# Score bound for the softmax: half-row reduction, scaling and offset moved onto the Vector engine

A Trainium2 kernel in raw Bass, reviewed for correctness before it was run.

## The reference

~~~python
import numpy as np
import jax
import jax.numpy as jnp
def _softmax(x, axis=-1):
    return jax.nn.softmax(x, axis=axis)
def _gelu(x):
    return jax.nn.gelu(x, approximate=True)
def _silu(x):
    return jax.nn.silu(x)
def _sigmoid(x):
    return jax.nn.sigmoid(x)
def _layernorm(x, axis=-1, eps=1e-05):
    m = jnp.mean(x, axis=axis, keepdims=True)
    v = jnp.var(x, axis=axis, keepdims=True)
    return (x - m) / jnp.sqrt(v + eps)
def _scatter_add(tgt, idx, src, axis=0):
    return tgt.at[idx].add(src)
def _segment_sum(src, seg, n):
    return jax.ops.segment_sum(src, seg, n)
kernel_name = 'mk_seq_postln_d1_jaxref_r4_bf6818'
def setup_inputs(seed: int=0):
    np.random.seed(seed)
    _w = jnp.asarray
    def _L0_attn_setup():
        import jax, jax.numpy as jnp
        import numpy as np
        DIM = 256
        HEADS = 16
        HEAD_DIM = DIM // HEADS
        SCALE = HEAD_DIM ** (-0.5)
        def apply_rope(x, theta=10000.0):
            n, d = (x.shape[2], x.shape[3])
            seq = jnp.arange(n, dtype=jnp.float32)
            inv = 1.0 / theta ** (jnp.arange(0, d, 2, dtype=jnp.float32) / d)
            freqs = seq[:, None] * inv[None, :]
            cos = jnp.cos(freqs)[None, None]
            sin = jnp.sin(freqs)[None, None]
            x1, x2 = jnp.split(x, 2, axis=-1)
            return jnp.concatenate([x1 * cos - x2 * sin, x1 * sin + x2 * cos], axis=-1)
        key = jax.random.key(seed)
        ks = jax.random.split(key, 7)
        s = DIM ** (-0.5)
        return {'x': jax.random.normal(ks[0], (2, 512, DIM), dtype=jnp.float32), 'Wqkv': jax.random.normal(ks[1], (3 * DIM, DIM), dtype=jnp.float32) * s, 'bqkv': jax.random.normal(ks[2], (3 * DIM,), dtype=jnp.float32) * 0.02, 'Wpre': jax.random.normal(ks[3], (HEADS, HEADS), dtype=jnp.float32) * HEADS ** (-0.5), 'Wpost': jax.random.normal(ks[4], (HEADS, HEADS), dtype=jnp.float32) * HEADS ** (-0.5), 'Wout': jax.random.normal(ks[5], (DIM, DIM), dtype=jnp.float32) * s, 'bout': jax.random.normal(ks[6], (DIM,), dtype=jnp.float32) * 0.02}
    _L0_attn_in = _L0_attn_setup()
    def _L0_ffn_setup():
        import jax, jax.numpy as jnp
        import numpy as np
        LN_EPS = 1e-05
        NORM_EPS = 1e-12
        def _layernorm(x, gamma, beta):
            mu = x.mean(axis=-1, keepdims=True)
            var = ((x - mu) ** 2).mean(axis=-1, keepdims=True)
            return (x - mu) * jax.lax.rsqrt(var + LN_EPS) * gamma + beta
        def _l2norm(x, axis):
            n = jnp.sqrt((x ** 2).sum(axis=axis, keepdims=True))
            return x / jnp.maximum(n, NORM_EPS)
        key = jax.random.key(seed)
        ks = jax.random.split(key, 4)
        B, N, D, E, S, H = (64, 64, 256, 16, 16, 64)
        x = jax.random.normal(ks[0], (B, N, D), dtype=jnp.float32)
        mu = jax.random.normal(ks[1], (D, E, S), dtype=jnp.float32) / np.sqrt(D)
        w1 = jax.random.normal(ks[2], (E, D, H), dtype=jnp.float32) * np.sqrt(2.0 / D)
        w2 = jax.random.normal(ks[3], (E, H, D), dtype=jnp.float32) * np.sqrt(2.0 / (H + D))
        return {'x': x, 'ln_gamma': jnp.ones((D,), jnp.float32), 'ln_beta': jnp.zeros((D,), jnp.float32), 'mu': mu, 'scale': jnp.ones((1,), jnp.float32), 'w1': w1, 'b1': jnp.zeros((E, H), jnp.float32), 'w2': w2, 'b2': jnp.zeros((E, D), jnp.float32)}
    _L0_ffn_in = _L0_ffn_setup()
    _d = {'L0_attn_x': _L0_attn_in['x'], 'L0_attn_Wqkv': _L0_attn_in['Wqkv'], 'L0_attn_bqkv': _L0_attn_in['bqkv'], 'L0_attn_Wpre': _L0_attn_in['Wpre'], 'L0_attn_Wpost': _L0_attn_in['Wpost'], 'L0_attn_Wout': _L0_attn_in['Wout'], 'L0_attn_bout': _L0_attn_in['bout'], 'L0_ffn_ln_gamma': _L0_ffn_in['ln_gamma'], 'L0_ffn_ln_beta': _L0_ffn_in['ln_beta'], 'L0_ffn_mu': _L0_ffn_in['mu'], 'L0_ffn_scale': _L0_ffn_in['scale'], 'L0_ffn_w1': _L0_ffn_in['w1'], 'L0_ffn_b1': _L0_ffn_in['b1'], 'L0_ffn_w2': _L0_ffn_in['w2'], 'L0_ffn_b2': _L0_ffn_in['b2']}
    _x0 = _d['L0_attn_x']
    _d['L0_attn_x'] = jax.random.normal(jax.random.fold_in(jax.random.key(seed), 1), (4, 2048, 256), dtype=_x0.dtype)
    del _x0
    return _d
def reference(L0_attn_x, L0_attn_Wqkv, L0_attn_bqkv, L0_attn_Wpre, L0_attn_Wpost, L0_attn_Wout, L0_attn_bout, L0_ffn_ln_gamma, L0_ffn_ln_beta, L0_ffn_mu, L0_ffn_scale, L0_ffn_w1, L0_ffn_b1, L0_ffn_w2, L0_ffn_b2):
    def _L0_attn_ref(x, Wqkv, bqkv, Wpre, Wpost, Wout, bout):
        import jax, jax.numpy as jnp
        import numpy as np
        DIM = 256
        HEADS = 16
        HEAD_DIM = DIM // HEADS
        SCALE = HEAD_DIM ** (-0.5)
        def apply_rope(x, theta=10000.0):
            n, d = (x.shape[2], x.shape[3])
            seq = jnp.arange(n, dtype=jnp.float32)
            inv = 1.0 / theta ** (jnp.arange(0, d, 2, dtype=jnp.float32) / d)
            freqs = seq[:, None] * inv[None, :]
            cos = jnp.cos(freqs)[None, None]
            sin = jnp.sin(freqs)[None, None]
            x1, x2 = jnp.split(x, 2, axis=-1)
            return jnp.concatenate([x1 * cos - x2 * sin, x1 * sin + x2 * cos], axis=-1)
        b, n, _ = x.shape
        qkv = x @ Wqkv.T + bqkv
        q, k, v = jnp.split(qkv, 3, axis=-1)
        reshape = lambda t: t.reshape(b, n, HEADS, HEAD_DIM).transpose(0, 2, 1, 3)
        q, k, v = (reshape(q), reshape(k), reshape(v))
        q = apply_rope(q)
        k = apply_rope(k)
        logits = jnp.einsum('bhid,bhjd->bhij', q, k) * SCALE
        logits = jnp.einsum('bhij,gh->bgij', logits, Wpre)
        attn = jax.nn.softmax(logits, axis=-1)
        attn = jnp.einsum('bhij,gh->bgij', attn, Wpost)
        out = jnp.einsum('bhij,bhjd->bhid', attn, v)
        out = out.transpose(0, 2, 1, 3).reshape(b, n, DIM)
        return out @ Wout.T + bout
    def _L0_ffn_ref(x, ln_gamma, ln_beta, mu, scale, w1, b1, w2, b2):
        import jax, jax.numpy as jnp
        import numpy as np
        LN_EPS = 1e-05
        NORM_EPS = 1e-12
        def _layernorm(x, gamma, beta):
            mu = x.mean(axis=-1, keepdims=True)
            var = ((x - mu) ** 2).mean(axis=-1, keepdims=True)
            return (x - mu) * jax.lax.rsqrt(var + LN_EPS) * gamma + beta
        def _l2norm(x, axis):
            n = jnp.sqrt((x ** 2).sum(axis=axis, keepdims=True))
            return x / jnp.maximum(n, NORM_EPS)
        B, N, D = x.shape
        _, E, S = mu.shape
        xn = _layernorm(x, ln_gamma, ln_beta)
        x_unit = _l2norm(xn, axis=-1)
        mu_unit = _l2norm(mu, axis=0)
        logits = jnp.einsum('bnd,des->bnes', x_unit * scale, mu_unit)
        dispatch = jax.nn.softmax(logits, axis=1)
        combine = jax.nn.softmax(logits.reshape(B, N, E * S), axis=-1).reshape(B, N, E, S)
        slot_in = jnp.einsum('bnd,bnes->besd', xn, dispatch)
        h = jax.nn.gelu(jnp.einsum('besd,edh->besh', slot_in, w1) + b1[None, :, None, :], approximate=False)
        slot_out = jnp.einsum('besh,ehd->besd', h, w2) + b2[None, :, None, :]
        out = jnp.einsum('besd,bnes->bnd', slot_out, combine)
        return out
    x = L0_attn_x
    x = _layernorm(x + _L0_attn_ref(x, L0_attn_Wqkv, L0_attn_bqkv, L0_attn_Wpre, L0_attn_Wpost, L0_attn_Wout, L0_attn_bout), axis=-1)
    x = _layernorm(x + _L0_ffn_ref(x, L0_ffn_ln_gamma, L0_ffn_ln_beta, L0_ffn_mu, L0_ffn_scale, L0_ffn_w1, L0_ffn_b1, L0_ffn_w2, L0_ffn_b2), axis=-1)
    return x
_drawn_inputs = setup_inputs
def setup_inputs(seed=0):
    import zlib
    import numpy as np
    out = dict(_drawn_inputs(seed))
    spreads = {'L0_ffn_ln_gamma': (1.0, 0.6),
     'L0_ffn_ln_beta': (0.0, 0.726),
     'L0_ffn_b1': (0.0, 0.8),
     'L0_ffn_b2': (0.0, 0.318)}
    factors = {'L0_attn_bqkv': 3.563,
     'L0_attn_bout': 2.7,
     'L0_ffn_mu': 8.0,
     'L0_ffn_w1': 4.74,
     'L0_ffn_w2': 3.887}
    for name, (base, spread) in spreads.items():
        noise = np.random.default_rng([zlib.crc32(name.encode()), seed]).standard_normal(out[name].shape)
        drawn = base * np.exp(spread * noise) if base else spread * noise
        out[name] = jnp.asarray(drawn.astype(out[name].dtype))
    for name, factor in factors.items():
        out[name] = (out[name] * factor).astype(out[name].dtype)
    return out
~~~

## The kernel before

This version passed the check below.

Parts that the change does not touch are left out, as marked.

~~~python
from contextlib import ExitStack
import math
import concourse.bass as bass
from concourse import mybir
import numpy as np
F32 = mybir.dt.float32
F32R = mybir.dt.float32r
F16 = mybir.dt.float16
I32 = mybir.dt.int32
ALU = mybir.AluOpType
ACT = mybir.ActivationFunctionType
X = mybir.AxisListType.X
P = 128
B, N, DIM = 4, 2048, 256
H, HD = 16, 16
HALF = HD // 2
KT = DIM // P
QI = P // H
HQ = QI // 2
HP = P // 2
TI = 16
NIT = N // (TI * QI)
TG = 8
GI = TG * QI
JT = N // P
NC = 4
CW = N // NC
JC = JT // NC
JH = JT // 2
LC = 3
NL = LC * CW
N2 = N // 2
GQ = H // 4
E, S, HID = 16, 16, 64
ES = E * S
EP = E // 2
PSCALE = 1024.0
LIFT = 14
RLIFT = 24
MDROP = PSCALE * 2.0 ** -RLIFT
ASCALE, KSCALE = 256.0, 16.0
SSCALE = 1.0 / (ASCALE * KSCALE)
LN_EPS = 1e-5
NORM_EPS2 = 1e-24
MAGIC = 1597463007.0
LOW = -3.0e38
NEWTON = 3
FIRST = dict(bias=1, y=4, residual=10, root1=(11, 4))
LATER = dict(norm=2, root2=(3, 4), turn_u=5, logits=6, keep=10, weigh=10, combine=10, turn_c=11)
LATER_END = dict(norm=2, root2=(3, 2), turn_u=6, logits=7, keep=8, weigh=8, combine=8, turn_c=9)
WHOLE = dict(bias=1, y=4, residual=5, root1=(6, 2), norm=11, root2=(12, 2), turn_u=13, logits=14, keep=15,
# ... lines 52 to 58 left out
def seq_layer(nc, x, xT, wqk, wv, bqk, bv, wpre, wpost, imask, wout, bout, gamma, beta, mu, scale,
              w1, b1, w2, b2, cos_t, sin_t, ident_d, out):
    ctx = ExitStack()
    with ctx:
        def sb(name, shape, dt=F32):
            return ctx.enter_context(nc.sbuf_tensor(name, shape, dt))
        def sem(name):
            return ctx.enter_context(nc.semaphore(name))
        d_x1 = nc.dram_tensor("d_x1", (B, NIT, P, DIM), F32).ap()
        d_xn = nc.dram_tensor("d_xn", (B, NIT, P, DIM), F32).ap()
        d_lg = nc.dram_tensor("d_lg", (B, NIT, P, ES), F32).ap()
        d_ct = nc.dram_tensor("d_ct", (B, NIT, P, KT, P), F32).ap()
        big = sb("big", [P, JT * H * GI])
        PT = big[:, :].bitcast(F16).rearrange("p (j g s i) -> p j g s i", j=JT, g=H, s=2)
        KH = sb("KH", [P, KT, N], F16)
        KL = sb("KL", [P, KT, N], F16)
        V = sb("V", [P, JT, H, 2, HD], F16)
        Q = sb("Q", [P, KT, N])
        AH = sb("AH", [P, TG, KT, P], F16)
        AL = sb("AL", [P, TG, KT, P], F16)
# ... lines 79 to 84 left out
        rt = sb("rt", [P, HP])
        wpre_s = sb("wpre_s", [P, H])
        wpre_q = sb("wpre_q", [P, H])
        wpost_s = sb("wpost_s", [P, H])
        imask_s = sb("imask_s", [P, QI])
        bqk_s = sb("bqk_s", [P, 4])
        bv_s = sb("bv_s", [P, DIM])
        wout_s = sb("wout_s", [P, GQ, DIM])
        bout_s = sb("bout_s", [P, DIM])
        gamma_s = sb("gamma_s", [P, DIM])
        beta_s = sb("beta_s", [P, DIM])
        scale_s = sb("scale_s", [P, 1])
        mu_s = sb("mu_s", [P, KT, ES])
        ident = sb("ident", [P, P])
        ones = sb("ones", [P, P])
        top = sb("top", [P, 2, 2])
        nb = sb("nb", [P, 2, 2])
        sums = sb("sums", [P, 2, 2])
        nm = sb("nm", [P, 2])
        ff = sb("ff", [P, 2, 2])
        ws = sb("ws", [P, 2, 2])
        rc = sb("rc", [P, 2])
        tot = sb("tot", [P, 2])
        rr = sb("rr", [P, 2, 2])
        rp = sb("rp", [P, 2, HP])
        ot = sb("ot", [P, GQ, P])
        xr = sb("xr", [P, DIM])
        xb = sb("xb", [P, DIM])
        t1 = sb("t1", [P, DIM])
        x1 = sb("x1", [P, DIM])
        xn = sb("xn", [P, DIM])
# ... lines 116 to 152 left out
        XN = part(JT * (DIM + 1)).rearrange("p (r d) -> p r d", r=JT)
        LG = pr[:, :, :].rearrange("p a n -> p (a n)").rearrange("p (r e) -> p r e", r=JT)
        CT = part(JT * ES).rearrange("p (r e) -> p r e", r=JT)
        MB = part(ES)
# ... lines 157 to 159 left out
        SO = part(KT * DIM).rearrange("p (k d) -> p k d", k=KT)
        HB = part(EP * S).rearrange("p (a s) -> p a s", a=EP)
# ... lines 162 to 169 left out
        psS = ctx.enter_context(nc.psum_tensor("psS", [P, NC, CW], F32))
        psP = ctx.enter_context(nc.psum_tensor("psP", [P, 2, CW], F32))
        psO = ctx.enter_context(nc.psum_tensor("psO", [P, CW], F32))
        psM = ctx.enter_context(nc.psum_tensor("psM", [P, CW], F32))
# ... lines 174 to 177 left out
        s_w = sem("s_w")
        s_xT = [sem("s_xT0"), sem("s_xT1")]
        s_qk = sem("s_qk")
        s_raw = sem("s_raw")
        s_v = sem("s_v")
        s_vc = sem("s_vc")
        s_vh = sem("s_vh")
        s_vl = sem("s_vl")
        s_rk = sem("s_rk")
        s_kh = sem("s_kh")
        s_rq = sem("s_rq")
        s_er = sem("s_er")
        s_kp = sem("s_kp")
        s_A = sem("s_A")
        s_S = sem("s_S")
        s_mx = sem("s_mx")
        s_exp = sem("s_exp")
        s_nb = sem("s_nb")
        s_nm = sem("s_nm")
        s_ws = sem("s_ws")
        s_f = sem("s_f")
        s_tot = sem("s_tot")
        s_rec = sem("s_rec")
        s_r0 = sem("s_r0")
        s_rh = sem("s_rh")
        s_rp = sem("s_rp")
        s_rl = sem("s_rl")
        s_ph = sem("s_ph")
        s_pl = sem("s_pl")
        s_plg = sem("s_plg")
        s_D = sem("s_D")
# ... lines 209 to 223 left out
        s_xuTc = sem("s_xuTc")
        s_L = sem("s_L")
        s_Lc = sem("s_Lc")
        s_nrm = sem("s_nrm")
        s_E = sem("s_E")
        s_C = sem("s_C")
        s_CT = sem("s_CT")
        s_CTc = sem("s_CTc")
        s_st = sem("s_st")
        s_ld = sem("s_ld")
        s_ldc = sem("s_ldc")
        s_mp = sem("s_mp")
        s_md = sem("s_md")
        s_ma = sem("s_ma")
        s_out = sem("s_out")
        FROM_ONE = [s_A, s_nb, s_nm, s_ws, s_f, s_tot, s_rec, s_r0, s_rp, s_rh, s_rl, s_pl, s_plg, s_D, s_F, s_y, s_mx, s_exp, s_ph,
                    s_mh, s_ml, s_oc, s_CTc, s_t1, s_xb, s_st, s_nw, s_out, s_er]
        block = ctx.enter_context(nc.Block())
        wpost_2 = wpost.rearrange("(p two) g -> p two g", two=2)[:, 0, :]
        imask_2 = imask.rearrange("(p two) i -> p two i", two=2)[:, 0, :]
        CONSTS = [(wpre_s[:, :], wpre), (wpost_s[0:HP, :], wpost_2), (wpost_s[HP:P, :], wpost_2),
                  (imask_s[0:HP, :], imask_2), (imask_s[HP:P, :], imask_2), (bqk_s[:, :], bqk),
                  (bv_s[:, :], bv), (wout_s[:, :, :], wout), (bout_s[:, :], bout),
                  (gamma_s[:, :], gamma), (beta_s[:, :], beta), (scale_s[:, :], scale),
                  (mu_s[:, :, :], mu), (ident[:, :], ident_d)]
        def apart(e):
            e.sem_inc(s_carry, 1)
        def barrier(e, k):
            e.drain().then_inc(s_gone, 1)
            e.wait_ge(s_gone, 5 * k)
            apart(e)
        LEAD = TG - 1
        NW = 8 * NEWTON + 1
        MP_MAXT, MP_MB, MP_SLOTS = 1, 2, 3
        MP_SIT, MP_H, MP_SO = 4, 5, 6
        MP = 6 + JT
        MD_CM, MD_DG = 1, 2
        MD_MB = 3
        MD_SUB = 4
        MD_REC, MD_SI, MD_SIT, MD_HB, MD_HZ, MD_SO = 9, 10, 11, 12, 13, 14
        MD_ROW = MD_SO
        MD_OUT = MD_ROW + 2 * JT + 1 + 3 + 4 * NEWTON
        MD = MD_OUT + 4
        MA = 6
        @block.sync
        def _(sp):
# ... lines 270 to 282 left out
            for b in range(B):
# ... lines 284 to 286 left out
                def row_load(r):
                    R = b * NIT + r
                    sp.wait_ge(s_xb, R + 1)
                    sp.dma_start(xr[:, :], x[b][r]).then_inc(s_xr, 16)
                def row_stores(r):
                    R = b * NIT + r
# ... lines 293 to 305 left out
                last = NIT - 1
                sp.wait_ge(s_A, tiles * 4 + 1)
                sp.dma_start(w1_s, w1).then_inc(s_ld, 16)
                sp.dma_start(w2_s, w2).then_inc(s_ld, 16)
                sp.wait_ge(s_st, (b + 1) * (64 * NIT) - 64 + 1)
                sp.wait_ge(s_pl, tiles * 2 + 1)
                sp.wait_ge(s_plg, tiles + 1)
                sp.dma_start(LG[:, 0:last, :], d_lg[b][0:last].rearrange("r p e -> p r e")).then_inc(s_ld, 16)
                sp.wait_ge(s_F, (b + 1) * (2 * NIT * NC) + NC)
                sp.dma_start(XN[:, 0:last, 0:DIM], d_xn[b][0:last].rearrange("r p d -> p r d")).then_inc(s_ld, 16)
                sp.dma_start(b1_s, b1).then_inc(s_ld, 16)
# ... lines 317 to 319 left out
                R = b * NIT + last
# ... lines 321 to 339 left out
        def _(g):
# ... lines 341 to 345 left out
            with g.Fori(0, B) as b:
                for c in range(NC):
# ... lines 348 to 361 left out
                    g.wait_ge(s_rq, base + 5)
                    g.tensor_tensor(Q[:, 1, n], tc, td, ALU.add).then_inc(s_rq, 1)
                g.wait_ge(s_rq, b * (6 * NC) + 6 * NC)
                apart(g)
                def mixq(it, t, fresh):
                    T = (b * NIT + it) * TI + t
                    if not fresh:
                        g.wait_ge(s_S, T * NC - (TG - 1) * NC)
                    g.wait_ge(s_A, T * 4 + 1)
                    for h in range(2):
                        i0 = it * (TI * QI) + (t * QI + h * HQ)
                        v = at[:, :, h * HP:(h + 1) * HP].rearrange("p k (g i) -> p k g i", g=H)
                        apart(g)
                        g.tensor_tensor(v, Q[:, :, bass.ds(i0, HQ)].unsqueeze(2).broadcast_to([P, KT, H, HQ]),
                                        wpre_q[:, :].unsqueeze(1).unsqueeze(3).broadcast_to([P, KT, H, HQ]),
                                        ALU.mult).then_inc(s_A, 1)
                def mixq_high(it, t):
                    T = (b * NIT + it) * TI + t
                    g.wait_ge(s_A, T * 4 + 2 + 1)
                    apart(g)
                    g.tensor_copy(AH[:, t % TG, :, :], at[:, :, :]).then_inc(s_A, 1)
                def mixq_low(it, t):
                    T = (b * NIT + it) * TI + t
                    g.wait_ge(s_A, T * 4 + 3 + 1)
                    g.tensor_tensor(AL[:, t % TG, :, :], at[:, :, :], AH[:, t % TG, :, :],
                                    ALU.subtract).then_inc(s_A, 1)
                def add_bias(r):
                    R = b * NIT + r
                    g.wait_ge(s_xr, R * 16 + 16)
                    g.wait_ge(s_t1, R + 1)
                    g.tensor_tensor(xb[:, :], xr[:, :], bout_s[:, :], ALU.add).then_inc(s_xb, 1)
                def newton(r, n0, n1, v, y, z, last):
                    R = b * NIT + r
                    for n in range(n0, n1):
# ... lines 396 to 403 left out
                        elif m == 2:
                            apart(g)
                            g.tensor_scalar(z, z, -0.5, 1.5, ALU.mult, ALU.add).then_inc(s_nw, 1)
                        else:
                            g.tensor_tensor(y, y, z, ALU.mult).then_inc(s_nw, 1)
# ... lines 409 to 431 left out
                def low(T, t, early):
                    g.wait_ge(s_ph, T * 2 + 2 + 1)
                    if not early:
                        g.wait_ge(s_D, (T - 1) * 2 + 1)
                    g.tensor_tensor(pl[:, t % 2, NL:N], pr[:, t % 2, NL:N], ph[:, t % 2, NL:N],
                                    ALU.subtract).then_inc(s_plg, 1)
                def lower_bound(T, t):
                    p = t % 2
                    g.wait_ge(s_nb, T * 2 + 2 + 1)
                    apart(g)
                    g.tensor_scalar(nm[:, p:p + 1], nb[:, p, 0:1], nb[:, p, 1:2], None, ALU.min).then_inc(s_nm, 1)
                def total(T, t):
                    p = t % 2
                    g.wait_ge(s_exp, T * 2 + 2 + 1)
                    g.wait_ge(s_f, T + 1 + 1)
                    g.tensor_tensor(ws[:, p, :], sums[:, p, :], ff[:, p, :], ALU.mult).then_inc(s_ws, 1)
                    g.wait_ge(s_ws, T + 1 + 1)
                    g.tensor_tensor(tot[:, p:p + 1], ws[:, p, 0:1], ws[:, p, 1:2], ALU.add).then_inc(s_tot, 1)
                def weights(T, t):
                    p = t % 2
                    g.wait_ge(s_rec, T + 1 + 1)
                    g.tensor_tensor(rr[:, p, :], ff[:, p, :], rc[:, p:p + 1].broadcast_to([P, 2]), ALU.mult)\
                     .then_inc(s_r0, 1)
                def post(T, t):
                    g.wait_ge(s_r0, T + 1 + 1)
                    g.wait_ge(s_rl, T + 1)
                    apart(g)
                    g.tensor_tensor(rp[:, :, :], rt[:, :].unsqueeze(1).broadcast_to([P, 2, HP]),
                                    rr[:, t % 2, :].unsqueeze(2).broadcast_to([P, 2, HP]), ALU.mult).then_inc(s_rp, 1)
                def post_high(T, t, early):
                    g.wait_ge(s_rp, T + 1 + 1)
                    if not early:
                        g.wait_ge(s_D, (T - 3) * 2 + 1)
                    apart(g)
                    g.tensor_copy(rh[:, t % 4, :, :], rp[:, :, :]).then_inc(s_rh, 1)
                def post_low(T, t):
                    g.wait_ge(s_rh, T + 1 + 1)
                    g.tensor_tensor(rl[:, t % 4, :, :], rp[:, :, :], rh[:, t % 4, :, :],
                                    ALU.subtract).then_inc(s_rl, 1)
                def slot(it, t, first, live=True):
                    T = (b * NIT + it) * TI + t
# ... lines 473 to 513 left out
        def _(a):
            barrier(a, 1)
            with a.Fori(0, B) as b:
                for c in range(NC):
                    if c >= 2:
                        a.wait_ge(s_rq, b * (6 * NC) + 6 * (c - 1))
                    for f in range(2):
                        a.wait_ge(s_qk, b * (4 * NC) + 4 * c + 2 + f + 1)
                        a.activation(raw[c % 2][:, f, :], psS[:, f, :], ACT.Identity,
                                     bias=bqk_s[:, f:f + 1]).then_inc(s_raw, 1)
                    if c == 0:
                        a.wait_ge(s_out, b * 64 + 1)
                    for h in range(2):
                        n_v = b * (2 * NC) + 2 * c + h
                        a.wait_ge(s_vc, n_v + 1)
                        a.activation(V[:, JC * c + 2 * h:JC * c + 2 * h + 2, :, 0, :], vb[h], ACT.Copy).then_inc(s_vh, 1)
                    for k, kr in enumerate((kr0, kr1)):
                        a.wait_ge(s_rk, b * (4 * NC) + 4 * c + 1 + k)
                        a.activation(KH[:, k, c * CW:(c + 1) * CW], kr, ACT.Copy,
                                     scale=KSCALE).then_inc(s_kh, 1)
                def bound(T, t, h):
                    p = t % 2
                    a.wait_ge(s_mx, T * 2 + h + 1 + 1)
                    a.activation(nb[:, p, h:h + 1], top[:, p, h:h + 1], ACT.Copy, bias=LIFT * math.log(2.0),
                                 scale=-SSCALE).then_inc(s_nb, 1)
                def exps(T, t, h, early):
                    p = t % 2
                    a.wait_ge(s_nb, T * 2 + h + 1 + 1)
                    if not early:
                        a.wait_ge(s_pl, (T - 2) * 2 + h + 1 + 1)
                        if h == 0:
                            a.wait_ge(s_tot, T - 2 + 1 + 1)
                        else:
                            a.wait_ge(s_plg, T - 2 + 1 + 1)
                    a.activation(pr[:, p, h * N2:(h + 1) * N2], psS[:, 2 * h:2 * h + 2, :].rearrange("p c n -> p (c n)"),
                                 ACT.Exp, bias=nb[:, p, h:h + 1], scale=SSCALE,
                                 accum_out=sums[:, p, h:h + 1]).then_inc(s_exp, 1)
                def factor(T, t, early):
                    p = t % 2
                    a.wait_ge(s_nm, T + 1 + 1)
                    if not early:
                        a.wait_ge(s_r0, T - 2 + 1 + 1)
                    a.activation(ff[:, p, :], nb[:, p, :], ACT.Exp, bias=nm[:, p:p + 1], scale=-1.0).then_inc(s_f, 1)
                def mixed_high(T, t, c, Gd):
                    hf, ih = c // 2, c % 2
                    a.wait_ge(s_D, T * 2 + hf + 1 + 1)
                    if t % TG == 0:
                        a.wait_ge(s_F, Gd * NC + 2 * hf + 2)
                    i0 = (t % TG) * QI + ih * HQ
                    a.activation(PT[:, hf * JH:(hf + 1) * JH, :, 0, i0:i0 + HQ],
                                 psP[:, ih, :].rearrange("p (j g i) -> p j g i", j=JH, g=H),
                                 ACT.Copy, scale=MDROP).then_inc(s_mh, 1)
                def highs(T, t, h, early):
                    cs = slice(h * N2, (h + 1) * N2)
                    a.wait_ge(s_exp, T * 2 + h + 1 + 1)
                    if not early:
                        a.wait_ge(s_D, (T - 2) * 2 + h + 1 + 1)
                    a.activation(ph[:, t % 2, cs], pr[:, t % 2, cs], ACT.Copy).then_inc(s_ph, 1)
                def turn(r):
                    R = b * NIT + r
                    a.wait_ge(s_xuT, R + 1)
                    a.activation(xuT[:, :, :], psM[:, 0:DIM].rearrange("p (k n) -> p k n", k=KT),
                                 ACT.Copy).then_inc(s_xuTc, 1)
                def weigh(r):
                    R = b * NIT + r
                    a.wait_ge(s_nrm, R + 1)
                    a.activation(ew[:, :], lg[:, :], ACT.Exp, bias=nrm[:, 0:1], scale=1.0,
                                 accum_out=es_[:, 0:1]).then_inc(s_E, 1)
                def store_c(r):
                    R = b * NIT + r
                    a.wait_ge(s_CT, R + 1)
                    a.activation(cT[:, :, :], psM[:, 0:ES].rearrange("p (k n) -> p k n", k=KT),
                                 ACT.Copy).then_inc(s_CTc, 1)
                def slot(it, t, first, live=True):
                    T = (b * NIT + it) * TI + t
                    G = (b * NIT + it) * 2
                    early = first and t < 2
                    def mixed(c):
                        if not (first and t < 2):
                            mixed_high(T - 2, (t - 2) % TI, c, G + (t - 2) // TG)
                    mixed(0)
                    mixed(1)
                    if live:
                        bound(T, t, 0)
                        exps(T, t, 0, early)
                        highs(T, t, 0, early)
                    for r, at in in_work(it):
                        if t == at.get("weigh"):
                            weigh(r)
                    mixed(2)
                    mixed(3)
                    if live:
                        bound(T, t, 1)
                        exps(T, t, 1, early)
                        highs(T, t, 1, early)
                        factor(T, t, early)
                    for r, at in in_work(it):
                        if t == at.get("turn_u"):
                            turn(r)
                        if t == at.get("turn_c"):
                            store_c(r)
                for it in range(NIT):
                    for t in range(TI):
                        slot(it, t, it == 0)
                slot(NIT, 0, False, False)
                slot(NIT, 1, False, False)
                turn(NIT - 1)
                weigh(NIT - 1)
                store_c(NIT - 1)
                for q in range(4):
                    a.wait_ge(s_md, b * MD + MD_SUB + q + 1)
                    v = LG[:, 4 * q:4 * q + 4, :]
                    a.activation(v, v, ACT.Exp).then_inc(s_ma, 1)
                a.wait_ge(s_md, b * MD + MD_HZ)
                for e2 in range(2):
                    rows = slice(e2 * HID, (e2 + 1) * HID)
                    a.activation(HDg[rows, :, e2 * S:(e2 + 1) * S], HB[rows, :, :], ACT.Gelu)\
                        .then_inc(s_ma, 1)
                a.wait_ge(s_md, b * MD + MD_OUT)
        @block.vector
        def _(v):
            v.wait_ge(s_const, 16 * len(CONSTS))
            v.tensor_scalar(wout_s[:, :, :], wout_s[:, :, :], 1.0 / PSCALE, None, ALU.mult).then_inc(s_setup, 1)
            v.wait_ge(s_setup, 2)
            v.tensor_scalar(wpre_q[:, :], wpre_s[:, :], ASCALE * float(HD) ** -0.5, None, ALU.mult).then_inc(s_setup, 1)
            v.tensor_tensor(rt[:, :].rearrange("p (g i) -> p g i", g=H),
                            wpost_s[:, :].unsqueeze(2).broadcast_to([P, H, HQ]),
                            imask_s[:, 0:QI:2].unsqueeze(1).broadcast_to([P, H, HQ]), ALU.mult).then_inc(s_setup, 1)
            v.wait_ge(s_setup, 4)
            v.tensor_scalar(rt[:, :], rt[:, :], 2.0 ** RLIFT, None, ALU.mult).then_inc(s_setup, 1)
            v.wait_ge(s_setup, 5)
            v.sem_inc(s_setup, 1)
            sq = big[:, 0:KT * ES].rearrange("p (k e) -> p k e", k=KT)
            mv_, my, mz, mi = (big[:, 1024 + 256 * k:1280 + 256 * k] for k in range(4))
            mi = mi.bitcast(I32)
            v.tensor_tensor(sq, mu_s[:, :, :], mu_s[:, :, :], ALU.mult).then_inc(s_setup, 1)
            v.wait_ge(s_setup, 8)
            v.tensor_scalar(mv_, psM[:, 0:ES], NORM_EPS2, None, ALU.max).then_inc(s_setup, 1)
            n = 9
            def link(ins):
# ... lines 654 to 667 left out
            with v.Fori(0, B) as b:
                v.memset(colmax[:, :], LOW).then_inc(s_dv, 1)
                for c in range(NC):
                    n_ = slice(c * CW, (c + 1) * CW)
# ... lines 672 to 674 left out
                    for f, (q0, q1), bias in ((0, (kc0, ks0), b0), (1, (ks1, kc1), b1_)):
                        v.wait_ge(s_qk, b * (4 * NC) + 4 * c + f + 1)
                        for dst, tab in (((q0, cos_s), (q1, sin_s)), ((q0, sin_s), (q1, cos_s)))[f]:
                            v.scalar_tensor_tensor(out=dst, in0=psS[:, 2 + f, :], scalar=bias, in1=tab[:, n_],
                                                   op0=ALU.add, op1=ALU.mult).then_inc(s_kp, 1)
                    v.wait_ge(s_kp, b * (4 * NC) + 4 * c + 4)
                    v.tensor_tensor(kr0, kc0, ks1, ALU.subtract).then_inc(s_rk, 1)
                    v.tensor_tensor(kr1, ks0, kc1, ALU.add).then_inc(s_rk, 1)
                    for h in range(2):
                        n_v = b * (2 * NC) + 2 * c + h
                        v.wait_ge(s_v, n_v + 1)
                        v.tensor_tensor(vb[h].rearrange("p j g d -> p j (g d)"),
                                        psP[:, h, :].rearrange("p (j d) -> p j d", j=2),
                                        bv_s[:, :].unsqueeze(1).broadcast_to([P, 2, DIM]),
                                        ALU.add).then_inc(s_vc, 1)
                    for k, kr in enumerate((kr0, kr1)):
                        v.wait_ge(s_kh, b * (2 * NC) + 2 * c + k + 1)
                        v.scalar_tensor_tensor(out=KL[:, k, n_], in0=kr, scalar=KSCALE, in1=KH[:, k, n_],
                                               op0=ALU.mult, op1=ALU.subtract).then_inc(s_rk, 1)
                    for h in range(2):
                        n_v = b * (2 * NC) + 2 * c + h
                        vh, vl = (V[:, JC * c + 2 * h:JC * c + 2 * h + 2, :, s_, :] for s_ in range(2))
                        v.wait_ge(s_vh, n_v + 1)
                        v.tensor_tensor(vl, vb[h], vh, ALU.subtract).then_inc(s_vl, 1)
                def half_max(T, t, h):
                    v.wait_ge(s_S, T * NC + 2 * h + 2)
                    v.tensor_reduce(top[:, t % 2, h:h + 1], psS[:, 2 * h:2 * h + 2, :].rearrange("p c n -> p (c n)"),
                                    X, ALU.max).then_inc(s_mx, 1)
                def mixed_low(T, t, c):
                    v.wait_ge(s_mh, T * NC + c + 1 + 1)
                    hf, ih = c // 2, c % 2
                    i0 = (t % TG) * QI + ih * HQ
                    js = slice(hf * JH, (hf + 1) * JH)
                    v.scalar_tensor_tensor(out=PT[:, js, :, 1, i0:i0 + HQ],
                                           in0=psP[:, ih, :].rearrange("p (j g i) -> p j g i", j=JH, g=H),
                                           scalar=MDROP, in1=PT[:, js, :, 0, i0:i0 + HQ],
                                           op0=ALU.mult, op1=ALU.subtract).then_inc(s_ml, 1)
                def out_copy(Gd, half, R, part):
                    if part == 0:
                        v.wait_ge(s_F, (Gd + 1) * NC + NC)
                        v.wait_ge(s_y, R + 1)
                    qs = slice(part * GQ // 2, (part + 1) * GQ // 2)
                    ins = v.tensor_reduce(ot[:, qs, half * GI:(half + 1) * GI],
# ... lines 718 to 720 left out
                def recip(T, t):
                    p = t % 2
                    v.wait_ge(s_tot, T + 1 + 1)
                    v.reciprocal(rc[:, p:p + 1], tot[:, p:p + 1]).then_inc(s_rec, 1)
                def low(T, t, h, early):
                    cs = (slice(0, N2), slice(N2, NL))[h]
                    v.wait_ge(s_ph, T * 2 + h + 1 + 1)
                    if not early:
                        v.wait_ge(s_D, (T - 2) * 2 + h + 1 + 1)
                    v.tensor_tensor(pl[:, t % 2, cs], pr[:, t % 2, cs], ph[:, t % 2, cs], ALU.subtract)\
                        .then_inc(s_pl, 1)
                STEPS = ("stats", "aggr", "var1", "var2", "half1", "centre", "norm2", "squares", "var3", "half2")
                DV = len(STEPS)
# ... lines 734 to 737 left out
                def residual(r):
                    R = b * NIT + r
                    v.wait_ge(s_y, R + 1 + 1)
                    v.wait_ge(s_xb, R + 1 + 1)
                    v.tensor_tensor(t1[:, :], psM[:, DIM:2 * DIM], xb[:, :], ALU.add).then_inc(s_t1, 1)
                def stats(r):
                    R = b * NIT + r
                    v.wait_ge(s_t1, R + 1 + 1)
                    done(v.bn_stats(st[:, :], t1[:, :]))
                def aggr(r):
                    R = b * NIT + r
# ... lines 749 to 751 left out
                def variances(r):
                    R = b * NIT + r
# ... lines 754 to 757 left out
                def halve1(r):
                    R = b * NIT + r
                    after(R, "var2")
                    done(v.tensor_scalar(ir[:, :], vr[:, :].bitcast(I32), 1, None, ALU.logical_shift_right))
                def seed1(r):
                    R = b * NIT + r
                    after(R, "half1")
                    v.tensor_scalar(yr[:, :].bitcast(I32), ir[:, :], -1.0, MAGIC, ALU.mult, ALU.add).then_inc(s_seed, 1)
                def centre(r):
                    done(v.scalar_tensor_tensor(out=t2[:, :], in0=t1[:, :], scalar=mv[:, 0:1], in1=gamma_s[:, :],
                                                op0=ALU.subtract, op1=ALU.mult))
                def norm1(r):
                    R = b * NIT + r
# ... lines 771 to 774 left out
                def norm2(r):
                    R = b * NIT + r
                    after(R, "centre")
                    v.scalar_tensor_tensor(out=xn[:, :], in0=t2[:, :], scalar=yr[:, 1:2], in1=beta_s[:, :],
                                           op0=ALU.mult, op1=ALU.add).then_inc(s_xn, 1)
                    v.sem_inc(s_dv, 1)
                def squares(r):
                    R = b * NIT + r
# ... lines 783 to 786 left out
                def bound(r):
                    R = b * NIT + r
                    after(R, "squares")
                    done(v.tensor_scalar(vq[:, :], tt[:, 0:1], NORM_EPS2, None, ALU.max))
                def halve2(r):
                    R = b * NIT + r
                    after(R, "var3")
                    done(v.tensor_scalar(iq[:, :], vq[:, :].bitcast(I32), 1, None, ALU.logical_shift_right))
                def seed2(r):
                    R = b * NIT + r
                    after(R, "half2")
                    v.tensor_scalar(yq[:, :].bitcast(I32), iq[:, :], -1.0, MAGIC, ALU.mult, ALU.add).then_inc(s_sq, 1)
                def keep(r):
                    R = b * NIT + r
# ... lines 801 to 803 left out
                def row_max(r):
                    R = b * NIT + r
                    v.wait_ge(s_Lc, R + 1)
                    v.tensor_reduce(nrm[:, 0:1], lg[:, :], X, ALU.max, negate=True).then_inc(s_nrm, 1)
                def column(r):
                    v.tensor_tensor(colmax[:, :], colmax[:, :], lg[:, :], ALU.max).then_inc(s_er, 1)
                def esum(r):
                    R = b * NIT + r
                    v.wait_ge(s_E, R + 1)
                    v.reciprocal(er[:, 0:1], es_[:, 0:1]).then_inc(s_er, 1)
                def combine(r):
                    R = b * NIT + r
# ... lines 816 to 856 left out
                def slot(it, t, first, live=True):
                    T = (b * NIT + it) * TI + t
# ... lines 859 to 894 left out
                v.wait_ge(s_mp, b * MP + MP_MAXT)
                v.tensor_reduce(cm, psM[:, 0:ES].rearrange("p (k n) -> p k n", k=KT), X, ALU.max).then_inc(s_md, 1)
                v.wait_ge(s_md, m0 + MD_CM)
                v.tensor_tensor(dg, ident[:, :].unsqueeze(1).broadcast_to([P, KT, P]),
                                cm.unsqueeze(2).broadcast_to([P, KT, P]), ALU.mult).then_inc(s_md, 1)
                v.wait_ge(s_mp, b * MP + MP_MB)
                v.tensor_copy(MB, psM[:, 0:ES]).then_inc(s_md, 1)
# ... lines 902 to 904 left out
                for q in range(4):
                    w = LG[:, 4 * q:4 * q + 4, :]
                    if q == 0:
                        v.memset(XN[:, :, DIM:DIM + 1], 1.0).then_inc(s_md, 1)
                    v.tensor_tensor(w, w, MB.unsqueeze(1).broadcast_to([P, 4, ES]), ALU.subtract).then_inc(s_md, 1)
                v.wait_ge(s_mp, b * MP + MP_SLOTS)
                v.reciprocal(rslot, psS[:, 0:2, DIM:DIM + 1].rearrange("p k a -> p (k a)")).then_inc(s_md, 1)
                v.wait_ge(s_md, m0 + MD_REC)
                v.tensor_tensor(si, psS[:, 0:2, 0:DIM], rslot.unsqueeze(2).broadcast_to([P, KT, DIM]),
                                ALU.mult).then_inc(s_md, 1)
                v.wait_ge(s_mp, b * MP + MP_SIT)
                v.tensor_copy(siT, psS[:, 2, :].rearrange("p (k e) -> p k e", k=KT)).then_inc(s_md, 1)
                v.wait_ge(s_mp, b * MP + MP_H)
                v.tensor_tensor(HB, psS[:, 3, 0:EP * S].rearrange("p (a s) -> p a s", a=EP),
                                b1_s.unsqueeze(2).broadcast_to([P, EP, S]), ALU.add).then_inc(s_md, 1)
                v.memset(HDg, 0.0).then_inc(s_md, 1)
                v.wait_ge(s_mp, b * MP + MP_SO)
                v.tensor_tensor(SO, psP[:, :, 0:DIM], b2_s, ALU.add).then_inc(s_md, 1)
                v.wait_ge(s_ldc, b * 32 + 32)
                for r in range(JT):
                    v.wait_ge(s_mp, b * MP + MP_SO + r + 1)
                    v.tensor_tensor(X1[:, r, :], psS[:, r % 4, 0:DIM], X1[:, r, :], ALU.add).then_inc(s_md, 1)
                    v.wait_ge(s_md, m0 + MD_ROW + 2 * r + 1)
                    v.bn_stats(sts[:, r, :], X1[:, r, :]).then_inc(s_md, 1)
# ... lines 929 to 957 left out
        def _(pe):
# ... lines 959 to 963 left out
            with pe.Fori(0, B) as b:
# ... lines 965 to 991 left out
                def scores(T, t, c, fresh):
                    k8 = t % TG
                    if c == 0:
                        pe.wait_ge(s_A, T * 4 + 4 + 1)
                    if not fresh:
                        pe.wait_ge(s_exp, (T - 1) * 2 + c // 2 + 1 + 1)
                    n = 0
                    for A_, K_ in ((AH, KH), (AL, KH), (AH, KL)):
# ... lines 1000 to 1004 left out
                def turn(T, t, hf, fresh):
                    if hf == 0:
                        pe.wait_ge(s_rl, T + 1 + 1)
                        pe.wait_ge(s_pl, T * 2 + 1 + 1)
                    else:
                        pe.wait_ge(s_pl, T * 2 + 2 + 1)
                        pe.wait_ge(s_plg, T + 1 + 1)
                    if not fresh:
                        pe.wait_ge(s_ml, T * NC + 2 * hf + 1)
# ... lines 1014 to 1036 left out
                def y(r):
                    R = b * NIT + r
# ... lines 1039 to 1043 left out
                def turn_u(r):
                    R = b * NIT + r
# ... lines 1046 to 1050 left out
                def logits(r):
                    R = b * NIT + r
# ... lines 1053 to 1056 left out
                def turn_c(r):
                    R = b * NIT + r
# ... lines 1059 to 1062 left out
                def slot(it, t, first, live=True):
                    T = (b * NIT + it) * TI + t
# ... lines 1065 to 1154 left out
def _tables():
# ... lines 1156 to 1158 left out
    for f in (np.cos, np.sin):
        t = f(freqs.astype(np.float64)).astype(np.float32).T
        both.append(np.ascontiguousarray(np.tile(t, (H, 1))))
    return both
def kernel(**inputs):
# ... lines 1164 to 1174 left out
    wo = np.tile(a["attn_Wout"].T.reshape(GQ, 4, 1, HD, DIM).transpose(1, 2, 3, 0, 4), (1, 2, 1, 1, 1))
    wo = wo.reshape(P, GQ, DIM)
    arrays = dict(
# ... lines 1178 to 1182 left out
        imask=np.tile(np.eye(QI, dtype=np.float32), (H, 1)),
# ... lines 1184 to 1192 left out
    args = {k: nc.dram_tensor("in_" + k, v.shape, F32, kind="ExternalInput").ap() for k, v in arrays.items()}
    out = nc.dram_tensor("out_0", (B, NIT, P, DIM), F32, kind="ExternalOutput").ap()
# ... lines 1195 to 1198 left out
~~~

## The change

The exponent bias for each half row of scores is `-SSCALE * max + LIFT * ln 2`. It used to take a Vector max into `top`, a semaphore hop, and a small ScalarE activation into `nb`. The new version has the Vector engine produce `nb` in one `tensor_tensor_reduce`: it adds a constant `lift`, scales by `-SSCALE` and folds with `min` into `accum_out`. This drops two short activations and one cross-engine hop per tile. The elementwise result goes to an fp16 buffer, `spare`, that nothing reads.

~~~diff
--- before.py
+++ after.py
@@ -96,9 +96,10 @@
         scale_s = sb("scale_s", [P, 1])
         mu_s = sb("mu_s", [P, KT, ES])
         ident = sb("ident", [P, P])
         ones = sb("ones", [P, P])
-        top = sb("top", [P, 2, 2])
+        lift = sb("lift", [P, 1])
+        spare = sb("spare", [P, N2], F16)
         nb = sb("nb", [P, 2, 2])
         sums = sb("sums", [P, 2, 2])
         nm = sb("nm", [P, 2])
         ff = sb("ff", [P, 2, 2])
@@ -189,9 +190,8 @@
         s_er = sem("s_er")
         s_kp = sem("s_kp")
         s_A = sem("s_A")
         s_S = sem("s_S")
-        s_mx = sem("s_mx")
         s_exp = sem("s_exp")
         s_nb = sem("s_nb")
         s_nm = sem("s_nm")
         s_ws = sem("s_ws")
@@ -235,9 +235,9 @@
         s_mp = sem("s_mp")
         s_md = sem("s_md")
         s_ma = sem("s_ma")
         s_out = sem("s_out")
-        FROM_ONE = [s_A, s_nb, s_nm, s_ws, s_f, s_tot, s_rec, s_r0, s_rp, s_rh, s_rl, s_pl, s_plg, s_D, s_F, s_y, s_mx, s_exp, s_ph,
+        FROM_ONE = [s_A, s_nb, s_nm, s_ws, s_f, s_tot, s_rec, s_r0, s_rp, s_rh, s_rl, s_pl, s_plg, s_D, s_F, s_y, s_exp, s_ph,
                     s_mh, s_ml, s_oc, s_CTc, s_t1, s_xb, s_st, s_nw, s_out, s_er]
         block = ctx.enter_context(nc.Block())
         wpost_2 = wpost.rearrange("(p two) g -> p two g", two=2)[:, 0, :]
         imask_2 = imask.rearrange("(p two) i -> p two i", two=2)[:, 0, :]
@@ -530,13 +530,8 @@
                     for k, kr in enumerate((kr0, kr1)):
                         a.wait_ge(s_rk, b * (4 * NC) + 4 * c + 1 + k)
                         a.activation(KH[:, k, c * CW:(c + 1) * CW], kr, ACT.Copy,
                                      scale=KSCALE).then_inc(s_kh, 1)
-                def bound(T, t, h):
-                    p = t % 2
-                    a.wait_ge(s_mx, T * 2 + h + 1 + 1)
-                    a.activation(nb[:, p, h:h + 1], top[:, p, h:h + 1], ACT.Copy, bias=LIFT * math.log(2.0),
-                                 scale=-SSCALE).then_inc(s_nb, 1)
                 def exps(T, t, h, early):
                     p = t % 2
                     a.wait_ge(s_nb, T * 2 + h + 1 + 1)
                     if not early:
@@ -593,18 +588,16 @@
                             mixed_high(T - 2, (t - 2) % TI, c, G + (t - 2) // TG)
                     mixed(0)
                     mixed(1)
                     if live:
-                        bound(T, t, 0)
                         exps(T, t, 0, early)
                         highs(T, t, 0, early)
                     for r, at in in_work(it):
                         if t == at.get("weigh"):
                             weigh(r)
                     mixed(2)
                     mixed(3)
                     if live:
-                        bound(T, t, 1)
                         exps(T, t, 1, early)
                         highs(T, t, 1, early)
                         factor(T, t, early)
                     for r, at in in_work(it):
@@ -632,8 +625,9 @@
                 a.wait_ge(s_md, b * MD + MD_OUT)
         @block.vector
         def _(v):
             v.wait_ge(s_const, 16 * len(CONSTS))
+            v.memset(lift[:, :], -LIFT * math.log(2.0) / SSCALE)
             v.tensor_scalar(wout_s[:, :, :], wout_s[:, :, :], 1.0 / PSCALE, None, ALU.mult).then_inc(s_setup, 1)
             v.wait_ge(s_setup, 2)
             v.tensor_scalar(wpre_q[:, :], wpre_s[:, :], ASCALE * float(HD) ** -0.5, None, ALU.mult).then_inc(s_setup, 1)
             v.tensor_tensor(rt[:, :].rearrange("p (g i) -> p g i", g=H),
@@ -697,10 +691,12 @@
                         v.wait_ge(s_vh, n_v + 1)
                         v.tensor_tensor(vl, vb[h], vh, ALU.subtract).then_inc(s_vl, 1)
                 def half_max(T, t, h):
                     v.wait_ge(s_S, T * NC + 2 * h + 2)
-                    v.tensor_reduce(top[:, t % 2, h:h + 1], psS[:, 2 * h:2 * h + 2, :].rearrange("p c n -> p (c n)"),
-                                    X, ALU.max).then_inc(s_mx, 1)
+                    v.tensor_tensor_reduce(out=spare[:, :], in0=psS[:, 2 * h:2 * h + 2, :].rearrange("p c n -> p (c n)"),
+                                           in1=lift[:, 0:1].broadcast_to([P, N2]), scale=-SSCALE, scalar=-LOW,
+                                           op0=ALU.add, op1=ALU.min,
+                                           accum_out=nb[:, t % 2, h:h + 1]).then_inc(s_nb, 1)
                 def mixed_low(T, t, c):
                     v.wait_ge(s_mh, T * NC + c + 1 + 1)
                     hf, ih = c // 2, c % 2
                     i0 = (t % TG) * QI + ih * HQ
~~~

## The check

The check is the build for the chip, then a run in the instruction-level simulator with its race detector on. The run must end, and the outputs must be finite and agree with the reference within bounds. The ways it can end:

A. it passes
B. a data race: two accesses to the same memory (SBUF, PSUM or DRAM) that nothing orders, a PSUM bank conflict among them
C. a semaphore race: a wait that different increments can meet, or an increment or clear that is not ordered with a wait and can change what the wait sees
D. deadlock or hang: instructions wait on each other for ever, whether the build finds the cycle, the simulator stops, or the run times out
E. NaN or inf turns up in an output or on the way
F. wrong values: finite, but they differ from the reference by more than the check allows
G. a read of memory that was never written or still holds another tile's data, or an access out of bounds
H. the build refuses the kernel: no space, an operand or instruction that the hardware rules do not allow, or a check of the builder such as low-precision accumulation
I. the chip stops the program with an error

## The review, before the run

**Algebra.** `lift` holds `-LIFT * ln2 / SSCALE`, which is -9.704 * 4096, about -39748. The instruction forms `(s + lift) * (-SSCALE)`, which equals `-SSCALE*s + LIFT*ln2`. The minimum of that is the old `nb`. The start value `-LOW` is 3.0e38, finite in fp32 and neutral for `min`. This assumes `scale` is applied after `op0` and `scalar` seeds the fold; the division by `SSCALE` in `lift` shows the author counted on that order.

**Precision.** The largest exponential stays near 2^14, inside fp16 for `ph`. `nb` is only a shift, and `exps`, `lower_bound` and `factor` all use the same stored value. Even a fold over fp16-rounded values would cancel. `spare` holds logit-sized numbers, far below 65504.

**`nb`, write after read (changed owner).** The Vector engine now writes `nb[:, t % 2, h]`. The earlier readers are ScalarE `exps(T-2)`, ScalarE `factor(T-2)` and Pool `lower_bound(T-2)`.
- `half_max(T, h)` waits `s_S >= T*NC + 2*h + 2`.
- PE `scores(T, c)` waited `s_exp >= (T-1)*2 + c//2 + 2`, which is `exps(T-1, h)`.
- On ScalarE, `factor(T-2)` stands before both `exps(T-1, ·)`, and it waited `s_nm`, so `lower_bound(T-2)` had finished too.
- `fresh` tiles skip the `s_exp` wait, but the previous batch's tail, with its `s_md`/`s_ma` exchange, should lie between.

**`nb`, read after write.** `exps` waits `T*2 + h + 2` and `lower_bound` waits `T*2 + 3`. There are two increments per tile, in the order the old `s_mx` had, from an initial one. The total is 2 * 1024 + 1 = 2049. `s_nb` stays in `FROM_ONE`, and its running producer changes from ScalarE to Vector. No second engine increments it in the loop.

**`nm`.** `lower_bound(T)` overwrites a value read by `factor(T-2)`. Its `s_nb` wait still implies `exps(T-1, 1)`, which is later than that read.

**PSUM `psS`.** Vector reads banks 2h and 2h+1. ScalarE reads them after `s_nb`, and PE rewrites them after `s_exp`. This is the old order with one hop less. The instruction has only one PSUM input; the other is SBUF.

**`lift`.** The memset carries no increment. It precedes the `wout_s` operation on the same in-order engine. That operation increments `s_setup`, and Vector waits on `s_setup` several times before the batch loop. The value is never rewritten.

**`spare`.** Vector writes it and nobody reads it. Successive writes overlap only on one in-order engine. Later in a batch, the `s_mh` waits in `mixed_low` probably also lie between the two halves; the first two tiles have no such waits. A detector that flagged same-engine write after write would object here, but no stale value can be consumed.

**Space.** `spare` costs 2 KiB per partition. The visible large tiles are `big` 64, `KH`/`KL` 16, `V` 16, `Q` 16 and `AH`/`AL` 8 KiB. `pr`, `ph`, `pl` and their companions add about 35 KiB, and constants and row tiles about 25 to 30. The sum is roughly 180 to 190 KiB. The Trainium skill's SBUF page gives about 208 usable, so it should fit, though some declarations are not shown.

**Shapes.** `in0`, `in1` and `out` are all [128, 1024]; `in1` has step 0. `accum_out` is [128, 1] fp32. The low-precision destination is only the discarded output.

**Deadlock.** ScalarE waits for Vector at the same place in the slot as before, and `half_max` waits only for PE. No new cycle appears.

**Least trust.** The `tensor_tensor_reduce` call itself: acceptance of `op1=ALU.min` with an fp16 `out` and a PSUM `in0`, and the place of `scale`. After that, the unsynchronised reuse of `spare`.

Chances: A 0.73, B 0.06, C 0.02, D 0.01, E 0.02, F 0.04, G 0.01, H 0.10, I 0.01.

Forecast: A.

## The result

The version failed with a data race.

~~~text
RaceCondition: Single-core race (core 0)
WRITE(spare) without proper synchronization with prior op WRITE(spare) which is DVE instruction #72, but this WRITE is only synchronized with DVE instructions through #71.
Prior Instruction I-25716 : DVE TENSOR_TENSOR_REDUCE_ADD_MIN wait:S[s_S]>=R[DVE_tmp_25713] out=[dt.float16@spare_set:[[1024, 128], [1, 1024]], dt.float32@nb_set:[[4, 128], [1, 1]]] in=[dt.float32@psS_set:[[2048, 128], [1, 1024]], dt.float32@lift_set:[[1, 128], [0, 1024]], 300000000000000000000000000000000000000, -0.000244140625] isa_opcode=174 verify=True op_name=TENSOR_TENSOR_REDUCE_ADD_MIN rd1_en=True subdim=0 shape=CustomDveShape.TTSS imm2=0.0 row=1 perf_max=0 stateful=False 
Current Instruction I-25720 : DVE TENSOR_TENSOR_REDUCE_ADD_MIN wait:S[s_S]>=R[DVE_tmp_25717] out=[dt.float16@spare_set:[[1024, 128], [1, 1024]], dt.float32@nb_set+1:[[4, 128], [1, 1]]] in=[dt.float32@psS_set+1024:[[2048, 128], [1, 1024]], dt.float32@lift_set:[[1, 128], [0, 1024]], 300000000000000000000000000000000000000, -0.000244140625] isa_opcode=174 verify=True op_name=TENSOR_TENSOR_REDUCE_ADD_MIN rd1_en=True subdim=0 shape=CustomDveShape.TTSS imm2=0.0 row=1 perf_max=0 stateful=False 
~~~

## The repair

A later version passed the same check. Against the failing version:

~~~diff
--- before.py
+++ after.py
@@ -686,18 +686,20 @@
                         v.scalar_tensor_tensor(out=KL[:, k, n_], in0=kr, scalar=KSCALE, in1=KH[:, k, n_],
                                                op0=ALU.mult, op1=ALU.subtract).then_inc(s_rk, 1)
                     for h in range(2):
                         n_v = b * (2 * NC) + 2 * c + h
                         vh, vl = (V[:, JC * c + 2 * h:JC * c + 2 * h + 2, :, s_, :] for s_ in range(2))
                         v.wait_ge(s_vh, n_v + 1)
                         v.tensor_tensor(vl, vb[h], vh, ALU.subtract).then_inc(s_vl, 1)
                 def half_max(T, t, h):
                     v.wait_ge(s_S, T * NC + 2 * h + 2)
+                    v.wait_ge(s_nb, T * 2 + h + 1)
+                    apart(v)
                     v.tensor_tensor_reduce(out=spare[:, :], in0=psS[:, 2 * h:2 * h + 2, :].rearrange("p c n -> p (c n)"),
                                            in1=lift[:, 0:1].broadcast_to([P, N2]), scale=-SSCALE, scalar=-LOW,
                                            op0=ALU.add, op1=ALU.min,
                                            accum_out=nb[:, t % 2, h:h + 1]).then_inc(s_nb, 1)
                 def mixed_low(T, t, c):
                     v.wait_ge(s_mh, T * NC + c + 1 + 1)
                     hf, ih = c // 2, c % 2
                     i0 = (t % TG) * QI + ih * HQ
                     js = slice(hf * JH, (hf + 1) * JH)
~~~

## Why

**The fault.** `spare = sb("spare", [P, N2], F16)` is a single buffer. Every `half_max` call writes all of it through `out=spare[:, :]`, and the only wait in front of the call is `v.wait_ge(s_S, T * NC + 2 * h + 2)`. That wait names the tensor engine's progress. It does not name the previous `half_max`.

The replaced reduction had no such collision. It wrote only `top[:, t % 2, h:h + 1]`, a different element for each of the two halves.

**The message.** Both instructions are TENSOR_TENSOR_REDUCE on DVE, and both write `spare_set` in full. The earlier one reads `psS_set` and writes `nb_set`, so it has `h = 0` and even `t`. The later one reads `psS_set+1024` and writes `nb_set+1`, so it has `h = 1` and the same parity. The `nb` elements are distinct, so the overlap is `spare` alone. The text gives no tile number. Too many lines are left out to count #72 to a trip.

**Why `s_S` does not order the two halves.** For `h = 1` the wait is `s_S >= 4T + 4`.
- The scores that raise it, `c = 2` and `c = 3`, wait at most for `s_exp >= (T-1)*2 + 1 + 1 + 1 = 2T + 1`.
- `s_exp` starts at one and gains two per tile, so 2T + 1 stands for `exps(T-1, 1)`.
- That call in turn waited for `half_max(T-1, 1)`.

Nothing on this path contains `half_max(T, 0)`. A `fresh` tile skips even the `s_exp` wait. The detector therefore knows DVE only up to an instruction before the first half: "only synchronized with DVE instructions through #71", while the earlier write is #72. Issue order on the Vector engine does not by itself show it that the earlier write is complete.

**The repair.** `v.wait_ge(s_nb, T * 2 + h + 1)` removes the race. `s_nb` is in `FROM_ONE` and each `half_max` adds one, so before call (T, h) a finished history reads 1 + 2T + h. For `h = 1` the wait is 2T + 2, which is reached only when `half_max(T, 0)` has completed. For the very first call it asks for one, which is already there, so it cannot block.

This is a real completion order between the writes and not a switch that mutes the checker. No result changes, because nothing reads `spare`.

The added `apart(v)` is only `e.sem_inc(s_carry, 1)`, which names no wait of its own, so by itself it does not order the writes. Whether the repair needs it is not settled, since no run shows the wait alone.

**What has no part in it.** The repair leaves every other changed line as it was, and the repaired version passes. That covers the uncounted `lift` memset, the fp16 output, `op1=ALU.min`, the place of `scale`, the seed `-LOW`, the removal of `bound`, `top` and `s_mx`, and the extra space.

**Not settled.** The message shows one pair, the two halves. Whether half 1 of one tile and half 0 of the next would also be flagged depends on the order inside the Vector and tensor engine `slot` functions, which is left out.

Two scratch buffers chosen by `h` might also serve. For a tile that is not fresh, the `s_S` wait already implies `exps(T-1, h)` and so `half_max(T-1, h)`. Not run.

## On a chip

By the code, only the checker objects to this pair of writes: `spare` is written in `half_max` alone and read nowhere, and the two `nb` elements are distinct, so no order of the two writes can change a result. The order is still not guaranteed, because the Trainium skill's page "VectorE: DVE Perf Modes" says the drain after a Vector operation is not a data-visibility fence; its measured cases are reads after writes, and this pair was not run on a chip.

## The review in hindsight

The review named the cause and chose another letter. It listed "the unsynchronised reuse of `spare`" among its least trusted places, yet gave B only 0.06.

The step that went wrong is "Successive writes overlap only on one in-order engine", followed by "no stale value can be consumed". The first leaned on program order on one engine; the review allowed that a detector could flag same-engine write after write, but gave that little weight. The second answers a question about values, while the check also refuses unordered accesses whose values do not matter.

The code showed how its own engine order is treated. Pool's `post` waits `g.wait_ge(s_rl, T + 1)`, its own earlier `post_low`, before it overwrites `rp`. `v.wait_ge(s_setup, 4)` stands before Vector rewrites `rt` in place.

The review did trace `s_S` back to `s_exp` for `nb`, but not for `spare`. The same trace for `spare` at `h = 1` ends at `exps(T-1, 1)` and never reaches `half_max(T, 0)`. The remark that the first two tiles have no `s_mh` waits had already found a pair with no such wait between.

Its conclusions on `lift`, the algebra, the space and the acceptance of the instruction agree with the passing repair.

## What to carry to other kernels

When a fused instruction gains an output that nobody reads, treat that scratch buffer as a real buffer: find what orders each full write after the one before, on the same engine too. Follow the existing waits back by number and see whether they include the previous writer, because a wait on another engine may reach only one trip further back. Here a wait on the instruction's own completion counter, set to the count before this call, closed the gap; each call adds one to that counter.
